# A change to a kernel

A Trainium2 kernel in raw Bass for eight cores. Each change is traced through the code before it is run; then its result is given, and at the end why.

## The inputs

From the reference program:

~~~python
kernel_name = 'mk_sandwich_d1_jaxref_1024_ff8ea4'
~~~

The reference program's inputs, by name, type and shape, before any split over the cores:

~~~text
L0_attn_x: float32 [2, 8192, 1024]
L0_attn_A_log: float32 [1024, 16]
L0_attn_W_B: float32 [16, 1024]
L0_attn_W_C: float32 [1024, 16]
L0_attn_D_skip: float32 [1024]
L0_attn_log_dt: float32 [1024]
L0_attn_W_in: float32 [2048, 1024]
L0_attn_b_in: float32 [2048]
L0_attn_W_out: float32 [1024, 1024]
L0_attn_b_out: float32 [1024]
L0_attn_ln_g: float32 [1024]
L0_attn_ln_b: float32 [1024]
L0_ffn_w1: float32 [4096, 1024]
L0_ffn_conv_w: float32 [4096, 1, 3]
L0_ffn_conv_b: float32 [4096]
L0_ffn_w2: float32 [1024, 4096]
~~~

## The kernel

This version passes the check below. Parts that the changes do not touch are left out, as marked.

~~~python
import numpy as np
import concourse.bass as bass
import concourse.mybir as mybir
from concourse.bass_utils import run_bass_kernel_spmd
F32 = mybir.dt.float32
BF16 = mybir.dt.bfloat16
F16 = mybir.dt.float16
F8 = mybir.dt.float8e4
I8 = mybir.dt.int8
AF = mybir.ActivationFunctionType
ALU = mybir.AluOpType
AXX = mybir.AxisListType.X
# ... lines 13 to 15 left out
TOWN = L // QPC
TLOC = TOWN + 2
KD = D // 128
# ... lines 19 to 30 left out
TC = 410
NTC = 5
NOWN = NTC
RUNS = [None] * NOWN + [(4 * i, 4 * i + 4) for i in range(12)]
NRUN = len(RUNS)
ROWT = TLOC + 127
# ... lines 37 to 48 left out
CHUNK_AT = {i + 1: v for i, v in RUN_AT.items() if v >= NOWN}
CHUNK_AT[0] = NOWN
STAT_AT = {i + 1: v for i, v in RUN_AT.items() if v < NOWN}
SEQ = [0, 1, 2, NOWN] + [RUN_AT[i] for i in sorted(RUN_AT)]
# ... lines 53 to 58 left out
BANK5 = [("stat", 1), ("stat", 2), ("chunk", NOWN)]
# ... lines 60 to 92 left out
class Signal:
# ... lines 94 to 98 left out
    def up(self, *key, by=1):
        self.n += by
        self.found[key] = self.n
        self.found["end"] = self.n
        return self.sem, by
    def dma(self, *key):
        return self.up(*key, by=16)
    def at(self, *key):
        return self.sem, self.known.get(key, 1)
    def last(self):
        return self.sem, self.n
    def end(self):
        return self.sem, self.known.get("end", 1)
# ... lines 112 to 115 left out
def write_program(known):
    nc = bass.Bass("TRN2", target_bir_lowering=False)
    signals = {}
    def sig(name):
        if name not in signals:
            signals[name] = Signal(nc, name, known)
        return signals[name]
    def DT(n, sh, dt=F32, kind="ExternalInput"):
        return nc.dram_tensor(n, sh, dt, kind=kind).ap()
    d_xo = DT("xo", [TLOC, D])
    d_xt = DT("xo_t", [128, KD * TLOC])
# ... lines 127 to 149 left out
    s_sz = nc.dram_tensor("s_sz", [D, TLOC], F32).ap()
    s_x2 = nc.dram_tensor("s_x2", [TLOC, D], F32).ap()
# ... lines 152 to 154 left out
    s_xm = nc.dram_tensor("s_xm", [S, TLOC], F32).ap()
# ... lines 156 to 170 left out
    def at(name, shape, dt_, size):
        addr = place[0]
        place[0] = (addr + size + 31) // 32 * 32
        return nc.alloc_sbuf_tensor_at(name, shape, dt_, offset=addr)
# ... lines 175 to 217 left out
    sb_xr = at("f_xr", [128, 2 * KD * 512], F32, 2 * KD * 512 * 4)
# ... lines 219 to 223 left out
    sb_xt = at("f_xt", [128, 2 * KD * TC], F32, 2 * KD * TC * 4)
    sb_ab = at("f_ab", [128, 4 * TC], F32, 4 * TC * 4)
    sb_mt = at("f_mt", [128, D], F32, D * 4)
    top = nc.sbuf_usable_end
    sb_o = over("f_o", [128, 3 * TC], F32, (top - 3 * TC * 4) // 32 * 32)
# ... lines 229 to 237 left out
    sb_xm32 = over("f_xm32", [80, TLOC], F32, zone4)
# ... lines 239 to 244 left out
    sb_xms = at("b_xms", [80, TLOC], BF16, TLOC * 2)
# ... lines 246 to 248 left out
    sb_y = at("b_y", [128, 3 * TC], F32, 3 * TC * 4)
    gst = (TC * 4 + 31) // 32 * 32
    gz_at = [gz_low, gz_low + gst] + [place[0] + i * gst for i in range(4)]
    place[0] = zone4 + 12288
    assert gz_at[-1] + TC * 4 <= place[0]
# ... lines 254 to 258 left out
    sb_gz = [over(f"b_gz{i}", [128, TC], F32, a) for i, a in enumerate(gz_at)]
    assert gz_at[-1] + TC * 4 <= top
# ... lines 261 to 309 left out
    VC = dict(ldt=0, gc=8, bc=16, binx=24, binz=32, dsk=40)
    def vc(name, i=0, n=1):
        return sb_vec.ap()[:, VC[name] + i:VC[name] + i + n]
    def wscale(i):
        return colw[:, 50 + i:51 + i]
    def capd(dram_ap, off, dims):
        return bass.AP(dram_ap.tensor, off, dims)
    def caps(h, off, dims):
        return bass.AP(h.ap().tensor, off, dims)
# ... lines 319 to 329 left out
    def c_over_s(h, width, off, n):
        return caps(h, off, [[width, 128], [0, S], [1, n]])
    def s_over_c(h, width, off, n):
        return caps(h, off, [[width, 128], [1, S], [0, n]])
    PIECES = ((0, 0, 0, 128), (1, 128, 0, 128), (2, 256, 0, 128), (3, 384, 102, 26))
    def run_x(v):
        if v < NOWN:
            h, o, w, step = ((sb_xt, 0, 2 * KD * TC, TC), (sb_xt, KD * TC, 2 * KD * TC, TC),
                             (sb_xu, 2 * TC, KD * XR // 2, XR // 2),
                             (sb_xt, 0, 2 * KD * TC, TC), (sb_xt, KD * TC, 2 * KD * TC, TC))[v]
            return h, o, w, TC, step
        return sb_xr, ((v + 1) % 2) * KD * 512, 2 * KD * 512, 512, 512
    def run_bank(v):
        return ps[3 + POS[v] % 2] if v else ps[0]
    def rawt_of(v):
# ... lines 345 to 350 stand in the diff
    DB_T, DB_V = sig("dskip_tensor"), sig("dskip_vector")
    ST_V = sig("stack_vector")
    NATLD = [sig(f"win_nat_loaded{k}") for k in range(KD)]
    SU_T, SU_V, SU_A, LATST = sig("setup_tensor"), sig("setup_vector"), sig("setup_scalar"), sig("logat_stored")
    XRLD = [sig("run_loaded0"), sig("run_loaded1")]
    RN_T, RN_V, RN_A = sig("run_tensor"), sig("run_vector"), sig("run_scalar")
    CH_T, Q_V = sig("chunk_tensor"), sig("q_vector")
    CO_V, CO_A = sig("cols_vector"), sig("cols_scalar")
    AB_T, AB_A = sig("abc_tensor"), sig("abc_scalar")
    XTLD, XN_V, XN_A = [sig(f"xt_loaded{k}") for k in range(NTC)], sig("norm_vector"), sig("norm_scalar")
    WRLD, WS_V, WS_A = [sig("wraw_loaded0"), sig("wraw_loaded1")], sig("wsplit_vector"), sig("wsplit_scalar")
    WR2LD = [sig(f"wraw2_loaded{k}") for k in range(3)]
    WM_V = sig("wscaled_vector")
    WI_T, WI_A, XZ = sig("win_tensor"), sig("win_scalar"), [sig(f"xz_stored{k}") for k in range(3)]
    LAB, P_A, G_T, G_V = [sig("logat_bc0"), sig("logat_bc1")], sig("p_scalar"), sig("g_tensor"), sig("g_vector")
    AM_T, AM_V, AMST, TOLD = sig("am_tensor"), sig("am_vector"), sig("am_stored"), sig("toep_loaded")
    Q_A, Q_T, XM_T, XM_V = sig("q_scalar"), sig("q_tensor"), sig("xmean_tensor"), sig("xmean_vector")
    XMST, XMLD, SH_T, SH_V = sig("xmean_stored"), sig("xmean_loaded"), sig("shift_tensor"), sig("shift_vector")
    BOLD, WO_V = sig("bout_loaded"), sig("bout_vector")
    GZLD, XNLD = [sig(f"gate_z_loaded{k}") for k in range(NGZ)], [sig("xown_loaded0"), sig("xown_loaded1")]
    GT_T, GT_V, GT_A = sig("gate_tensor"), sig("gate_vector"), sig("gate_scalar")
    LN_T, LN_V, LN_A, LN_G = sig("ln_tensor"), sig("ln_vector"), sig("ln_scalar"), sig("ln_gpsimd")
    X2ST, XQST = [sig("x2_stored0"), sig("x2_stored1")], [sig("xq_stored0"), sig("xq_stored1")]
    PKLD = [sig("wabs_loaded0"), sig("wabs_loaded1")]
    WQST = [sig("wq_stored0"), sig("wq_stored1")]
    W1LD = [sig(f"w1q_loaded{k}") for k in range(8)]
    WCKLD = [sig("wquant_loaded0"), sig("wquant_loaded1")]
    W1SLD = [sig("w1s_loaded0"), sig("w1s_loaded1")]
    W2LD = [sig(f"w2raw_loaded{k}") for k in range(4)]
    QW_G, F_G = sig("wquant_gpsimd"), sig("ffn1_gpsimd")
    QW_T, QW_V, QW_A = sig("wquant_tensor"), sig("wquant_vector"), sig("wquant_scalar")
    XQLD, X2LD = [sig("xq_loaded0"), sig("xq_loaded1")], [sig("x2res_loaded0"), sig("x2res_loaded1")]
    F_T, F_V, F_A = sig("ffn1_tensor"), sig("ffn1_vector"), sig("ffn1_scalar")
    K_T, K_V, K_A = sig("hquant_tensor"), sig("hquant_vector"), sig("hquant_scalar")
    H_T, H_V, H_A, H_G = sig("ffn2_tensor"), sig("ffn2_vector"), sig("ffn2_scalar"), sig("ffn2_gpsimd")
    OUT = [sig("out_stored0"), sig("out_stored1")]
    def sc(f, t, n=1):
        return sb_sc.ap()[:, f * NT + t:f * NT + t + n]
    RS4, NB4, NMU, AM, MX, KR, KK, RC = range(8)
    FB = 9 * NT
    def fcol(w, f, i=0, n=4):
        return sb_sc.ap()[:, FB + w * 24 + f * 4 + i:FB + w * 24 + f * 4 + i + n]
    def hcolumn(t, f, n=1):
        return sb_sc.ap()[:, FB + 120 + t * 4 + f:FB + 120 + t * 4 + f + n]
    statb = sb_sc.ap()[:, FB + 184:FB + 208]
    def tile_rows(t):
# ... lines 397 to 402 stand in the diff
    def ys(lo, k, c, n):
        o = k * XR + c
        return (xl if lo else xh)[:, o:o + n]
    def wz(lo, s, k):
        o = k * XR + s * 128
        return (xl if lo else xh)[:, o:o + 128]
    def y_slot(q):
        return sb_y.ap()[:, (q % 3) * TC:(q % 3) * TC + TC]
    def y_unit(lo, q):
        u, mo = divmod(q, KD)
        return ys(lo, mo, u * TC, TC)
    def item_bank(q):
        return ps[(4, 5, 7)[q % 3]][:, 0:TC]
    def wcc_of(c):
        return (sb_wca, sb_wcb)[c % 2].ap()
# ... lines 418 to 452 left out
    HQ = [(sb_hqx, 1024, XR, 16 * XR), (sb_hq1, 0, 256, KH * 128), (sb_hqx, 2304, XR, 16 * XR), (sb_hq3, 0, 256, KH * 128)]
    def hq_half(tt, half):
        h, o, row, width = HQ[tt % 4]
        return caps(h, o + half * 8 * row, [[width, 128], [row, 8], [1, 256]])
    def hq_of(tt, kh):
        h, o, row, width = HQ[tt % 4]
        return caps(h, o + (kh // 2) * row + (kh % 2) * 128, [[width, 128], [1, 128]])
    def w1_of(k, mh):
        o = (mh // 16 * 8 + k) * XROW + 2560 + (mh % 16) * 128
        return sb_w1q.ap()[:, o:o + 128]
    def w1s_of(k, g):
        o = (g // 4 % 2 * 8 + k) * 2048 + 1536 + (g % 4) * 128
        return sb_w1s.ap()[:, o:o + 128]
    def sync(e):
        for t, d in ((sb_vec, d_vec), (sb_la, d_alog)):
# ... lines 468 to 473 stand in the diff
        for j in range(2):
            s_wr(e, j)
        for t, d in ((sb_rev, d_rev), (sb_sh1, d_sh1), (sb_i01, d_i01), (sb_pcol, d_pcol), (sb_zc, d_zc), (sb_cw, d_cw),
                     (sb_hcol, d_hcol)):
            e.dma_start(out=t.ap(), in_=d).then_inc(*CONST.dma())
        e.dma_start(out=s_am[:, 0:128], in_=d_zpad).then_inc(*AMST.dma())
        e.wait_ge(*SU_V.at("lat"))
        for dc in range(KD):
            e.dma_start(out=capd(s_logat, dc * 128, [[D, S], [1, 128]]), in_=sb_lat.ap()[dc * 16:(dc + 1) * 16, :]
                        ).then_inc(*LATST.dma())
# ... lines 484 to 489 stand in the diff
                if LAST[j - 3] == i:
                    s_wr(e, j)
            e.wait_ge(*WI_A.at("out", i))
            e.dma_start(out=capd(s_sz, mi * 128 * TLOC + n * TC, [[TLOC, 128], [1, TC]]),
                        in_=sb_o.ap()[:, (i % 3) * TC:(i % 3) * TC + TC]).then_inc(*XZ[i % 3].dma(i))
            if i == AT_LAB or (i + 1 in AT_P and i + 1 > min(AT_P)):
                for s in AT_P[i + 1 if i != AT_LAB else min(AT_P)]:
                    if s == 0:
                        e.wait_ge(*LATST.end())
                        e.wait_ge(*XN_V.end())
                    elif s > 1:
                        e.wait_ge(*P_A.at(s - 2))
                    e.dma_start(out=sb_lab.ap()[:, (s % 2) * D:(s % 2) * D + D],
                                in_=capd(s_logat, s * D, [[1, 1], [0, 128], [1, D]])).then_inc(*LAB[s % 2].dma(s))
            if i == AT_AM:
                e.wait_ge(*AM_V.end())
                e.dma_start(out=s_am[:, 128:256], in_=sb_amt.ap()).then_inc(*AMST.dma())
                e.wait_ge(*AMST.end())
                e.dma_start(out=caps(sb_toep, 0, [[S * NQ, 128], [NQ, S], [1, NQ]]),
                            in_=capd(s_am, 0, [[1, 128], [256, S], [1, NQ]])).then_inc(*TOLD.dma())
            if i == AT_WCT:
                e.wait_ge(*XN_V.end())
                for g in range(3):
                    e.dma_start(out=sb_wc32.ap()[32 * g:32 * g + 16, :], in_=d_wct).then_inc(*WCTLD.dma())
            if i == AT_WSUM:
                e.wait_ge(*G_V.end())
                e.dma_start(out=sb_bo.ap(), in_=d_bout).then_inc(*BOLD.dma())
            if i == AT_TOEP:
                e.wait_ge(*XM_V.end())
                for g in range(4):
                    x = sb_xmt.ap()[32 * g:32 * g + 17, :]
                    src = bass.AP(x.tensor, x.offset + 1, [[4 * NQ, 16], [NQ, 4], [1, 128]])
                    e.dma_start(out=capd(s_xm, g * TLOC + 1, [[128, 16], [4 * TLOC, 4], [1, 128]]), in_=src
                                ).then_inc(*XMST.dma())
                x = sb_xmt.ap()
                for o, col in ((0, 0), (16 * 4 * NQ + 1, TOWN + 1)):
                    src = bass.AP(x.tensor, x.offset + o, [[32 * 4 * NQ, 4], [NQ, 4], [1, 1]])
                    e.dma_start(out=capd(s_xm, col, [[TLOC, 4], [4 * TLOC, 4], [1, 1]]), in_=src,
                                allow_slow_non_contiguous=True).then_inc(*XMST.dma())
                e.wait_ge(*XMST.end())
                for g in range(5):
                    e.dma_start(out=sb_xm32.ap()[16 * g:16 * g + 16, :], in_=s_xm).then_inc(*XMLD.dma())
# ... lines 532 to 536 left out
        for t in range(NT + 3):
            if 1 <= t <= NT:
                h = tile_rows(t - 1)
                e.wait_ge(*LN_A.at("x2", t - 1))
                e.dma_start(out=capd(s_x2, (t - 1) * 128 * D, [[D, h], [1, D]]),
                            in_=sb_y4.ap()[0:h, ((t - 1) % 2) * D:((t - 1) % 2) * D + D]).then_inc(*X2ST[(t - 1) % 2].dma(t - 1))
# ... lines 543 to 551 left out
            if t in (12, 14, 16, 17):
                e.wait_ge(*GT_T.at("mm", min(t - 1, 15) if t < 17 else 16))
                for j in ((t - 12) // 2 if t < 17 else 3, (t - 12) // 2 + 4 if t < 17 else 7):
                    e.dma_start(out=caps(sb_w1q, (j // 4) * 8 * XROW + 2560 + (j % 4) * 512, [[16 * XROW, 128], [XROW, KD], [1, 512]]),
                                in_=capd(s_wq, j * 512, [[NCK * 2048, 128], [DH, KD], [1, 512]])).then_inc(*W1LD[j].dma())
# ... lines 557 to 559 left out
        for t in range(16):
            if t > 1:
                e.wait_ge(*H_V.at("out", t - 2))
                e.dma_start(out=capd(d_out, (t - 2) * 128 * D, [[D, 128], [1, D]]),
                            in_=sb_x2t.ap()[:, (t % 2) * D:(t % 2) * D + D]).then_inc(*OUT[t % 2].dma(t - 2))
                e.wait_ge(*OUT[t % 2].last())
            e.dma_start(out=sb_x2t.ap()[:, (t % 2) * D:(t % 2) * D + D],
                        in_=capd(s_x2, (1 + t * 128) * D, [[D, 128], [1, D]])).then_inc(*X2LD[t % 2].dma(t))
            if t in (1, 5, 9):
                p = (t + 3) // 4
                e.wait_ge(*F_T.at("mm", p, KH - 1))
                if p == 1:
                    e.wait_ge(*XQST[0].at(6))
                    e.wait_ge(*LN_A.at("xq", 16))
                    e.dma_start(out=capd(s_xq, 6 * 128 * KD * WU + 128, [[KD * WU, 128], [WU, KD], [1, 2]]),
                                in_=caps(sb_xq16, 0, [[2 * KD, 128], [2, KD], [1, 2]])).then_inc(*XQST[1].dma(7))
                    e.wait_ge(*XQST[1].at(7))
                s_xqld(e, p + 1)
        for t in range(14, 16):
            e.wait_ge(*H_V.at("out", t))
            e.dma_start(out=capd(d_out, t * 128 * D, [[D, 128], [1, D]]),
                        in_=sb_x2t.ap()[:, (t % 2) * D:(t % 2) * D + D]).then_inc(*OUT[t % 2].dma(t))
        e.wait_ge(*OUT[0].end())
        e.wait_ge(*OUT[1].end())
# ... lines 584 to 589 stand in the diff
    def s_xt(e, n):
        h, o, w, _, step = run_x(n)
        e.dma_start(out=caps(h, o, [[w, 128], [step, KD], [1, TC]]),
                    in_=capd(d_xt, n * TC, [[KD * TLOC, 128], [TLOC, KD], [1, TC]])).then_inc(*XTLD[n].dma())
    def wr_slot(j):
        return j % 2 if j < 8 else (j - 8) % 3
    def wr_of(j):
        return sb_wr2.ap() if wr_slot(j) == 2 else sb_wr.ap()[:, wr_slot(j) * D:wr_slot(j) * D + D]
    def wr_loaded(j):
        return (WRLD if j < 8 else WR2LD)[wr_slot(j)].at(j)
    def s_wr(e, j):
        if j > 1:
            e.wait_ge(*WS_V.at(j - 2))
        e.dma_start(out=wr_of(j), in_=d_win[8 + j]).then_inc(*WRLD[j % 2].dma(j))
    def s_gz(e, q):
# ... lines 605 to 614 left out
        e.dma_start(out=sb_gz[q % NGZ].ap(), in_=capd(s_sz, mo * 128 * TLOC + u * TC, [[TLOC, 128], [1, TC]])
                    ).then_inc(*GZLD[q % NGZ].dma(q))
    def s_xown(e, t):
        h = tile_rows(t)
        e.dma_start(out=sb_xn.ap()[0:h, (t % 2) * D:(t % 2) * D + D],
                    in_=capd(d_xo, t * 128 * D, [[D, h], [1, D]])).then_inc(*XNLD[t % 2].dma(t))
    def s_xqst(e, v):
        e.wait_ge(*LN_A.at("xq", min(4 + 2 * v, 15)))
        e.dma_start(out=s_xq[v * 128:v * 128 + 128, :], in_=sb_xqs.ap()).then_inc(*XQST[v % 2].dma(v))
    def s_xqld(e, p):
        c, n = 0, width(p)
        while c < n:
            v, o = divmod(128 * FIRST[p] + 2 - 384 + c, WU)
            m = min(WU - o, n - c)
            e.dma_start(out=caps(sb_xq, c, [[KD * WX, 128], [WX, KD], [1, m]]),
                        in_=capd(s_xq, v * 128 * KD * WU + o, [[KD * WU, 128], [WU, KD], [1, m]])).then_inc(*XQLD[p % 2].dma(p))
            c += m
    def tensor(e):
        e.wait_ge(*VECLD.end())
        e.wait_ge(*SU_V.at("dt"))
        e.matmul(ps[7][:, 0:8], ones_bc, dt[:, 0:8], start=True, stop=True).then_inc(*SU_T.up("dtsum"))
        t_sums(e)
        e.wait_ge(*SELLD.end())
        e.wait_ge(*SU_A.at("ln"))
# ... lines 639 to 644 stand in the diff
                e.matmul(ps[3 + jh][32 * g:32 * g + 32, :], sb_wbt.ap()[:, ic * 32:ic * 32 + 32],
                         sb_nat.ap()[:, ic * D + jh * 512:ic * D + jh * 512 + 512], start=ic < 4, stop=ic > 3,
                         tile_position=(0, 32 * g)).then_inc(*SU_T.up("mt"))
        e.wait_ge(*B5_V.at("stat", 0))
        for jc in range(KD):
# ... lines 650 to 656 stand in the diff
            t_run(e, v)
            t_stat(e, v)
        t_run(e, NOWN)
        t_ab(e, 1)
        for i, (mi, n) in enumerate(GROUPS):
            e.wait_ge(*WS_V.at(mi))
            if mi == 0:
                e.wait_ge(*XN_V.at("lo", n, 1))
            if i > 2:
                e.wait_ge(*WI_A.at("out", i - 3))
            for pi in range(3):
                for k in range(KD):
                    e.matmul(ps[i % 3][:, 0:TC], wz(pi == 1, mi % 3, k), xs(pi == 2, k, n * TC, TC),
                             start=pi == 0 and k == 0, stop=pi == 2 and k == KD - 1).then_inc(*WI_T.up(i))
            if i in AB_AT:
                t_ab(e, AB_AT[i])
# ... lines 673 to 686 left out
            if i == AT_DBC:
                e.wait_ge(*RN_V.end())
                for k in range(KD):
                    e.matmul(ps[3 + k // 4][:, (k % 4) * 128:(k % 4) * 128 + 128], col_bc(vc("dsk", k)), ident,
# ... lines 691 to 756 left out
        for half in range(2):
# ... lines 758 to 788 left out
    def t_item(e, q):
        u, mo = divmod(q, KD)
        c = u * TC
# ... lines 792 to 799 left out
        for pi in range(3):
            w = wxl if pi == 1 else wxh
            for k in range(KD):
                e.matmul(out, w[:, mo * D + k * 128:mo * D + k * 128 + 128], xs(pi == 2, k, c, TC),
# ... lines 804 to 806 left out
        e.matmul(out, sb_wcs.ap()[:, mo * 128:(mo + 1) * 128], sb_xms.ap()[:, c:c + TC], start=False, stop=True
                 ).then_inc(*GT_T.up("item", q))
    def t_wout(e, t, half):
        h = tile_rows(t)
        out = ps[(t % 2) * 2 + half][0:h, :]
        if half == 0:
            e.wait_ge(*GT_V.at("lo", tile_item(t)))
# ... lines 814 to 828 left out
        return sb_first.ap()
    def bank5_free(*key):
        return B5_V.at(*BANK5[BANK5.index(key) - 1])
    def t_xsum(e, v, w, out, stop, key):
        h, o, width_, n, step = run_x(v)
        for k in range(KD):
            g = k % 4
            e.matmul(out[32 * g:32 * g + 32, 0:n], w[:, k * 32:k * 32 + 32],
                     caps(h, o + k * step, [[width_, 128], [1, n]]), start=k < 4, stop=stop and k > 3,
                     tile_position=(0, 32 * g)).then_inc(*RN_T.up(key, v))
    def t_sqsum(e, v):
        n = run_x(v)[3]
        for k in range(KD):
            g = k % 4
            e.wait_ge(*RN_A.at("sq", v, k // 4))
# ... lines 844 to 850 stand in the diff
        if v == 0:
            t_xsum(e, 0, sb_mgz.ap(), ps[2], True, "x")
            return
        if POS[v] > 2:
            e.wait_ge(*RN_V.at("rawt", SEQ[POS[v] - 2]))
        e.wait_ge(*run_loaded(v))
        t_xsum(e, v, mg, run_bank(v), False, "x")
        t_sqsum(e, v)
    def t_stat(e, n):
        e.wait_ge(*(RN_V.at("rawt", n) if n else RN_V.at("sums")))
        if n == 1:
            e.wait_ge(*SU_V.at("m"))
        elif n > 1:
            e.wait_ge(*bank5_free("stat", n))
        for i, c, j, m in PIECES:
            e.matmul(ps[5][:, 8 * n + 2 * i:8 * n + 2 * i + 2], rawt_of(n)[:, c - j:c - j + 128], sb_sel.ap()[:, 16:18],
                     start=True, stop=True).then_inc(*SC_T.up(n))
    def t_own(e):
        e.wait_ge(*RN_V.at("rawt", NOWN - 1))
# ... lines 870 to 878 left out
    def t_c12(e):
# ... lines 880 to 883 left out
        for jc in range(KD):
            e.matmul(ps[5][:, 416:432], col_bc(vc("bc", jc)), sb_m.ap()[:, jc * 16:jc * 16 + 16], start=jc == 0,
                     stop=False).then_inc(*SH_T.up())
        for ic in range(KD):
            e.matmul(ps[5][:, 416:432], col_bc(vc("binx", ic)), sb_wbt.ap()[:, ic * 32:ic * 32 + 16], start=False,
                     stop=ic == KD - 1).then_inc(*SH_T.up("c12"))
    def t_shift(e):
        e.wait_ge(*CO_V.at("past"))
        for f in range(2):
            for j, (mat, c0) in enumerate(((sb_sh1.ap(), CPAST), (col_first(), CPAST - 1))):
                e.matmul(ps[5][:, 310 + f * NT:310 + (f + 1) * NT], mat, cc((R1, TM)[f], c0, c0 + NT),
                         start=j == 0, stop=j == 1).then_inc(*SH_T.up("xc"))
    def t_chunks(e, v):
        c0, c1 = RUNS[v]
        e.wait_ge(*RN_V.at("rawt", v))
        e.wait_ge(*bank5_free("chunk", v))
        for j in range(c1 - c0):
            e.matmul(ps[5][:, j * RV:j * RV + RV], rawt_of(v)[:, j * 128:j * 128 + 128],
# ... lines 902 to 907 stand in the diff
            for i, c, j, m in PIECES:
                o = f * 4 * NTC + n * 4 + i
                e.matmul(ps[6 + f][:, c:c + m], col_bc(sb_cab.ap()[:, o:o + 1]), ident[:, j:j + m],
                         start=True, stop=True).then_inc(*AB_T.up(n))
    def t_g(e, s):
        e.wait_ge(*P_A.at(s))
        if s == 0:
            e.wait_ge(*CO_V.at("u"))
            e.wait_ge(*AB_A.end())
        if s > 1:
            e.wait_ge(*G_V.at(s - 2))
        for dc in range(KD):
            e.matmul(ps[6 + s % 2][:, dc * 64:dc * 64 + 64], sb_p.ap()[:, (s % 2) * D + dc * 128:(s % 2) * D + dc * 128 + 128],
                     caps(sb_u, s * NC, [[S * NC, 128], [1, 64]]), start=True, stop=True).then_inc(*G_T.up(s))
    def t_q(e, q, h):
# ... lines 923 to 944 left out
    def t_rbc(e, p):
        last = FIRST[p] + TILES[p]
        e.wait_ge(*LN_V.at("rc", last))
        if p == 0:
            e.wait_ge(*GT_V.at("lo", NITEM - 1))
# ... lines 950 to 962 left out
    def t_ffn1_tile(e, p, g):
# ... lines 964 to 969 left out
        if p == 0:
            if g == 0:
                e.wait_ge(*GT_V.at("lo", NITEM - 1))
# ... lines 973 to 992 left out
    def t_kbc(e, p):
        e.wait_ge(*K_V.at("k", p))
        for i in range(TILES[p]):
            e.matmul(kbanks(p)[1][:, i * 128:i * 128 + 128], col_bc(fcol(p, 2, i, 1)), ident, start=True, stop=True
                     ).then_inc(*K_T.up("bc", p))
# ... lines 998 to 1015 left out
    def vector(e):
        e.memset(sb_one.ap(), 1.0).then_inc(*SU_V.up())
        e.memset(sb_cst.ap()[:, 0:1], -MAGIC).then_inc(*SU_V.up())
        e.memset(sb_cst.ap()[:, 1:2], -0.5).then_inc(*SU_V.up())
        e.memset(mg, 0.0).then_inc(*SU_V.up())
        e.memset(sb_sq1.ap(), 0.0).then_inc(*SU_V.up())
        e.memset(sb_first.ap(), 0.0).then_inc(*SU_V.up())
        e.wait_ge(*SU_V.last())
        e.memset(sb_first.ap()[0:1, 0:1], 1.0).then_inc(*SU_V.up())
        e.memset(sb_sq1.ap()[:, 17:18], INV1024).then_inc(*SU_V.up())
        e.memset(caps(sb_mg, 16, [[KD * 32, 128], [32, KD]]), INV1024).then_inc(*SU_V.up())
        e.memset(sb_mgz.ap(), 0.0).then_inc(*SU_V.up("zero"))
        e.memset(sb_rowt.ap()[:, TLOC:ROWT], 0.0).then_inc(*SU_V.up("pad"))
        e.wait_ge(*VECLD.end())
        e.wait_ge(*SU_A.at("dt"))
        e.tensor_scalar(dt[:, 0:8], dt[:, 0:8], 1e-4, 1.0, op0=ALU.max, op1=ALU.min).then_inc(*SU_V.up("dt"))
        e.wait_ge(*SU_V.last())
        e.tensor_scalar(dt[:, 8:16], dt[:, 0:8], -1.0, None, op0=ALU.mult).then_inc(*SU_V.up())
        e.wait_ge(*SU_V.last())
        e.wait_ge(*SU_A.at("ea"))
        for dc in range(KD):
            sl = la[:, dc * 16:(dc + 1) * 16]
            e.tensor_scalar(sl, sl, dt[:, 8 + dc:9 + dc], None, op0=ALU.mult).then_inc(*SU_V.up("la"))
        e.wait_ge(*SU_A.at("abar"))
        e.tensor_scalar(la, la, 1e-8, 1.0 - 1e-8, op0=ALU.max, op1=ALU.min).then_inc(*SU_V.up("clip"))
        e.wait_ge(*SU_T.at("dtsum"))
        e.tensor_reduce(dt[:, 16:17], ps[7][:, 0:8], axis=AXX, op=ALU.add).then_inc(*SU_V.up())
        e.wait_ge(*SU_V.last())
        e.tensor_scalar(dt[:, 16:17], dt[:, 16:17], INV1024 * INV1024, None, op0=ALU.mult).then_inc(*SU_V.up())
        v_rawt(e, 0, "sums")
# ... lines 1046 to 1051 stand in the diff
        e.wait_ge(*SU_T.at("m"))
        e.wait_ge(*RN_T.at("ones", 0))
        for jc in range(KD):
            e.tensor_scalar(mg[:, jc * 32:jc * 32 + 16], ps[5][:, jc * RV:jc * RV + 16], dt[:, 16:17], vc("gc", jc),
                            op0=ALU.mult, op1=ALU.mult).then_inc(*SU_V.up())
        e.wait_ge(*SU_V.last())
        e.tensor_copy(caps(sb_mgz, 0, [[KD * 32, 128], [32, KD], [1, 16]]), caps(sb_mg, 0, [[KD * 32, 128], [32, KD], [1, 16]])
# ... lines 1059 to 1067 stand in the diff
        v_rawt(e, 2)
        v_normlo(e, 0, 1)
        v_stat(e, 2)
        v_wlo(e, 0)
        v_rawt(e, 0)
        v_rawt(e, NOWN)
        v_norm(e, 1, 0)
        v_wlo(e, 1)
        v_norm(e, 1, 1)
        v_wlo(e, 2)
        for hh in range(2):
            v_normlo(e, 1, hh)
        for i, (mi, n) in enumerate(GROUPS):
            if i in CHUNK_AT:
                v_chunks(e, CHUNK_AT[i])
            if i in RUN_AT:
                v_rawt(e, RUN_AT[i])
# ... lines 1085 to 1090 left out
            if i in NORM_AT:
                v_norm(e, *NORM_AT[i])
# ... lines 1093 to 1109 left out
            if i == AT_DBC:
                e.tensor_tensor(sb_dsb.ap(), vc("dsk", 0, KD), vc("binx", 0, KD), op=ALU.mult).then_inc(*DB_V.up())
# ... lines 1112 to 1283 left out
    def v_rawt(e, v, key="rawt"):
        n = run_x(v)[3]
        e.wait_ge(*(RN_T.at("x", 0) if v == 0 and key == "rawt" else RN_T.at("sq", v, 1)))
        if v == 0 and key == "rawt":
            e.wait_ge(*SC_T.at(0))
            e.wait_ge(*RN_V.at("sums"))
            e.tensor_tensor(rawt_of(0), ps[2][:, 0:n], rawt_of(0), op=ALU.add).then_inc(*RN_V.up("rawt", 0))
            return
        if v > NOWN:
            e.wait_ge(*CH_T.at(v - 1))
        e.tensor_copy(rawt_of(v), run_bank(v)[:, 0:n]).then_inc(*(RN_V.up("rawt", v) if key == "rawt" else RN_V.up(key)))
# ... lines 1295 to 1346 left out
    def v_wlo(e, j):
        e.wait_ge(*WS_A.at(j))
        e.tensor_tensor(split_of(j, 1), wr3(j), split_of(j, 0), op=ALU.subtract).then_inc(*WS_V.up(j))
    def wr3(j):
        return wr_of(j).rearrange("p (k m) -> p k m", k=KD)
    def split_of(j, part):
        if j < 8:
            return caps((sb_xh, sb_xl)[part], (j % 3) * 128, [[KD * XR, 128], [XR, KD], [1, 128]])
        h = ((sb_wxh, sb_wxl) if j < 16 else (sb_woh, sb_wol))[part]
        return caps(h, (j % 8) * D, [[KD * D, 128], [128, KD], [1, 128]])
    def x_of(n, k):
        h, o, w, _, step = run_x(n)
        return caps(h, o + k * step, [[w, 128], [1, TC]])
    def ab_of(n, f):
        return sb_ab.ap()[:, (n % 2) * 2 * TC + f * TC:(n % 2) * 2 * TC + f * TC + TC]
# ... lines 1362 to 1376 stand in the diff
        if s == 0:
            e.wait_ge(*G_V.at("zero"))
        e.tensor_copy(caps(sb_cf, (s % 2) * 512 + 1, [[1024, 128], [64, KD], [1, 63]]),
                      caps(sb_a128, s, [[128, 128], [16, KD], [0, 63]])).then_inc(*G_V.up())
        e.wait_ge(*G_V.last())
        e.wait_ge(*G_T.at(s))
        e.tensor_tensor_scan(sb_h.ap()[:, s * 512:s * 512 + 512], cf, ps[6 + s % 2], 0.0, op0=ALU.mult, op1=ALU.add
                             ).then_inc(*G_V.up(s))
    def pk_of(c):
        return sb_pk.ap()[:, (c % 2) * 2048:(c % 2) * 2048 + 2048]
    def wck_of(c):
        return sb_wck[c % 4].ap()
    def mv(which, t):
        return sb_mv.ap()[:, which * 40 + 2 * t:which * 40 + 2 * t + 2]
    def v_stats(e, y, h, dest, t, sg, key):
# ... lines 1392 to 1397 left out
    def v_gate(e, q):
        e.wait_ge(*GZLD[q % NGZ].at(q))
        if q > 2:
            e.wait_ge(*GT_V.at("lo", q - 3))
# ... lines 1402 to 1404 left out
    def v_gatelo(e, q):
        e.wait_ge(*GT_A.at("hi", q))
        e.tensor_tensor(y_unit(1, q), y_slot(q), y_unit(0, q), op=ALU.subtract).then_inc(*GT_V.up("lo", q))
# ... lines 1408 to 1472 left out
    def v_h8(e, t):
        p = PASS_OF[t]
        i = t - FIRST[p]
        e.wait_ge(*(K_T.at("bc", p) if p else K_A.at("kbc", 0)))
        if t > 1:
            e.wait_ge(*K_A.at("hq", t - 2, 1))
        for half in range(2):
# ... lines 1480 to 1497 left out
        for half in range(2):
# ... lines 1499 to 1503 left out
        b = 4 + (t % 2) * 2
        rs = hcolumn(t, 0)
        x = sb_x2t.ap()[:, (t % 2) * D:(t % 2) * D + D]
        e.wait_ge(*H_A.at("x", t))
        e.scalar_tensor_tensor(x, pair(b), rs, x, op0=ALU.mult, op1=ALU.add).then_inc(*H_V.up("stt", t))
        H_V.found[("out", t)] = H_V.n
    def scalar(e):
        e.wait_ge(*VECLD.end())
        e.activation(dt[:, 0:8], vc("ldt", 0, 8), AF.Exp).then_inc(*SU_A.up("dt"))
        e.activation(la, la, AF.Exp).then_inc(*SU_A.up("ea"))
        a_sq(e, 0)
        e.wait_ge(*SU_V.at("la"))
        e.activation(la, la, AF.Exp).then_inc(*SU_A.up("abar"))
        e.wait_ge(*SU_V.at("clip"))
# ... lines 1518 to 1526 stand in the diff
        a_sq(e, NOWN)
        a_ab(e, 1)
        a_whi(e, 1)
        a_xn(e, 1, 0)
        a_whi(e, 2)
        a_sq(e, RUN_AT[0])
        a_xn(e, 1, 1)
        for i, (mi, n) in enumerate(GROUPS):
            e.wait_ge(*WI_T.at(i))
            if i > 2:
                e.wait_ge(*XZ[i % 3].at(i - 3))
            e.activation(sb_o.ap()[:, (i % 3) * TC:(i % 3) * TC + TC], ps[i % 3][:, 0:TC], AF.Silu, bias=vc("binz", mi)
                         ).then_inc(*WI_A.up("out", i))
            for j in range(3, NZ):
                if LAST[j - 3] == i:
                    a_whi(e, j)
            if i in SQ_AT:
                a_sq(e, SQ_AT[i])
# ... lines 1545 to 1614 left out
    def a_wsign(e, c):
# ... lines 1616 to 1618 left out
        e.activation(sb_wq8.ap()[:, (c % 2) * 1024:(c % 2) * 1024 + 1024], wcc_of(c), AF.Sign,
                     bias=sb_cst.ap()[:, 0:1], saturate=False).then_inc(*QW_A.up("tern", c))
# ... lines 1621 to 1623 left out
    def a_ln(e, t):
# ... lines 1625 to 1629 left out
        e.activation(sb_cc.ap()[0:h, :], y, AF.Identity, bias=sc(NMU, t)[0:h, :]).then_inc(*LN_A.up("c", t))
    def a_ln2(e, t):
        h, b = tile_rows(t), (t % 2) * D
        y = sb_y4.ap()[0:h, b:b + D]
        e.wait_ge(*LN_A.at("c", t))
        e.activation(y, y, AF.Identity, bias=sc(NB4, t)[0:h, :]).then_inc(*LN_A.up("x2", t))
    def a_quant(e, t):
        h = tile_rows(t)
        e.wait_ge(*LN_V.at("k", t))
        if t > 2:
            e.wait_ge(*LN_T.at("xq", t - 3))
        e.activation(sb_q.ap()[0:h, (t % 3) * D:(t % 3) * D + D], sb_cc.ap()[0:h, :], AF.Copy, scale=sc(KK, t)[0:h, :],
                     bias=HALF16).then_inc(*LN_A.up("q", t))
    def a_wabs(e, wi, c, ck, col):
        e.activation(ck, ck, AF.Abs, accum_out=colw[:, col:col + 1]).then_inc(*QW_A.up("absc", wi, c))
# ... lines 1645 to 1652 stand in the diff
                         caps(h, o + half * 4 * step, [[w, 128], [step, 4], [1, n]]), AF.Square
                         ).then_inc(*RN_A.up("sq", v, half))
    def a_cols(e, c0, c1, key):
        e.wait_ge(*CO_V.at("i1", key))
        e.activation(cc(R1, c0, c1), cc(V1, c0, c1), AF.Sqrt).then_inc(*CO_A.up())
        e.wait_ge(*CO_V.at("i2", key))
        e.activation(cc(V2, c0, c1), cc(V2, c0, c1), AF.Sqrt).then_inc(*CO_A.up(key))
    def a_whi(e, j):
        e.wait_ge(*wr_loaded(j))
        if 2 < j < 8:
            e.wait_ge(*WI_T.at(LAST[j - 3]))
        elif 7 < j < 16:
            if j == 8:
                e.wait_ge(*G_T.end())
                e.wait_ge(*QW_V.at("absc", NCK - 1))
            e.wait_ge(*WM_V.at(j))
        elif j == 16:
            e.wait_ge(*Q_T.end())
        e.activation(split_of(j, 0), wr3(j), AF.Copy).then_inc(*WS_A.up(j))
    def a_ab(e, n):
        e.wait_ge(*AB_T.at(n))
        if n > 1:
            e.wait_ge(*XN_V.at("x", n - 2, 1))
        for f in range(2):
            e.activation(ab_of(n, f), ps[6 + f][:, 0:TC], AF.Copy).then_inc(*AB_A.up(n))
# ... lines 1678 to 1684 stand in the diff
    def a_xq(e, t):
        h = tile_rows(t)
        e.wait_ge(*LN_T.at("xq", t))
        src = bass.AP(psq.tensor, psq.offset, [[8192, 128], [128, KD], [1, h]])
        if t == 0:
            e.wait_ge(*GT_T.at("item", NITEM - 1))
        if t < 4:
            m = 128 if t < 3 else 2
            e.activation(caps(sb_xq, t * 128, [[KD * WX, 128], [WX, KD], [1, m]]),
                         bass.AP(psq.tensor, psq.offset, [[8192, 128], [128, KD], [1, m]]), AF.Copy, bias=-HALF16
                         ).then_inc(*LN_A.up("xq" if t < 3 else "xqd", t))
        if t > 3 and t % 2 and t < 16:
            e.wait_ge(*XQST[(t - 5) // 2 % 2].at((t - 5) // 2))
        if 2 < t < 16:
            e.activation(caps(sb_xqs, (t + 1) % 2 * 128, [[KD * WU, 128], [WU, KD], [1, h]]), src, AF.Copy, bias=-HALF16
                         ).then_inc(*LN_A.up("xq", t))
        if t == 16:
            e.activation(caps(sb_xq16, 0, [[2 * KD, 128], [2, KD], [1, h]]), src, AF.Copy, bias=-HALF16
# ... lines 1703 to 1719 left out
    def a_silu(e, p, g):
        e.wait_ge(*F_V.at("conv", p, g))
        e.activation(hs_of(p, g), hs_of(p, g), AF.Silu, bias=cwb[:, 96 + g:97 + g]).then_inc(*F_A.up("silu", p, g))
# ... lines 1723 to 1730 left out
    def a_ffn1(e, p):
        for g in range(KH + 1):
# ... lines 1733 to 1746 left out
            if p == 1 and g < KH:
# ... lines 1748 to 1750 left out
                e.activation(sb_w2q.ap()[:, g * 1024:g * 1024 + 1024], wck_of(g), AF.Sign, bias=sb_cst.ap()[:, 0:1],
                             saturate=False).then_inc(*QW_A.up("tern2", g))
        a_abs(e, p, KH - 1)
    def a_kbc(e):
        n = COLS[0]
        e.wait_ge(*K_T.at("bc", 0))
# ... lines 1757 to 1762 left out
            for half in range(2):
                a_hcast(e, FIRST[p] + i, half)
            if i == 1:
                a_ffn2(e, AT_EDGE[p])
    def a_hcast(e, t, half):
        if t > 3:
            e.wait_ge(*H_T.at("mm", t - 4, 1))
        elif t == 0:
            e.wait_ge(*GT_T.at("mm", 9))
        e.wait_ge(*K_V.at("hk", t, half))
        e.activation(hq_half(t, half), h8_rows(t, half, [[1, 256]]), AF.Copy).then_inc(*K_A.up("hq", t, half))
    def a_ffn2(e, t):
        x = sb_x2t.ap()[:, (t % 2) * D:(t % 2) * D + D]
        e.wait_ge(*H_G.at("nb", t))
# ... lines 1777 to 1792 stand in the diff
            if v == NOWN + 3:
                g_stat(e, 3)
            if v == NOWN + 5:
                g_stat(e, 4)
        for c in range(NCK):
            if c < 2:
                e.wait_ge(*RN_T.end())
            else:
                e.wait_ge(*QW_V.at("absc", c - 2))
            e.dma_start(out=pk_of(c), in_=d_w1[:, c * 2048:c * 2048 + 2048]).then_inc(*PKLD[c % 2].dma(c))
        for j in range(8, 24):
            if j < 10:
                e.wait_ge(*WS_V.at(7))
            elif j == 10:
# ... lines 1807 to 1809 left out
            e.dma_start(out=wr_of(j), in_=d_win[j - 8] if j < 16 else d_wout[:, (j - 16) * D:(j - 15) * D]
                        ).then_inc(*WR2LD[wr_slot(j)].dma(j))
# ... lines 1812 to 1869 left out
    def g_run(e, v):
        e.dma_start(out=caps(sb_xr, ((v + 1) % 2) * KD * 512, [[2 * KD * 512, 128], [512, KD], [1, 512]]),
                    in_=capd(d_xr, RUNS[v][0] * 128, [[KD * NC * 128, 128], [NC * 128, KD], [1, 512]])
                    ).then_inc(*XRLD[(v + 1) % 2].dma(v))
    def g_stat(e, n):
        def stat(i):
            return caps(sb_st, 8 * n + i, [[8 * NTC, 128], [2, 4]])
        var, r1, t, nm = (sb_stt.ap()[:, 4 * i:4 * i + 4] for i in range(4))
        ca, cb = (sb_cab.ap()[:, f * 4 * NTC + 4 * n:f * 4 * NTC + 4 * n + 4] for f in range(2))
        root = caps(sb_cst, 1, [[2, 128], [0, 4]])
        e.wait_ge(*B5_V.at("stat", n))
        if n:
            e.wait_ge(*SC_G.last())
        e.tensor_scalar(nm, stat(0), -1.0, None, op0=ALU.mult).then_inc(*SC_G.up())
        e.wait_ge(*SC_G.last())
        e.tensor_tensor(var, nm, nm, op=ALU.mult).then_inc(*SC_G.up())
        e.wait_ge(*SC_G.last())
        e.tensor_tensor(var, stat(1), var, op=ALU.subtract).then_inc(*SC_G.up())
        e.wait_ge(*SC_G.last())
        e.tensor_scalar(r1, var, EPS, None, op0=ALU.add).then_inc(*SC_G.up())
        e.wait_ge(*SC_G.last())
        e.tensor_tensor(r1, r1, root, op=ALU.pow).then_inc(*SC_G.up())
        e.wait_ge(*SC_G.last())
        e.tensor_tensor(t, var, r1, op=ALU.mult).then_inc(*SC_G.up())
        e.wait_ge(*SC_G.last())
        e.tensor_tensor(t, t, r1, op=ALU.mult).then_inc(*SC_G.up())
        e.wait_ge(*SC_G.last())
        e.tensor_scalar(t, t, EPS, None, op0=ALU.add).then_inc(*SC_G.up())
        e.wait_ge(*SC_G.last())
        e.tensor_tensor(t, t, root, op=ALU.pow).then_inc(*SC_G.up())
        e.wait_ge(*SC_G.last())
        e.tensor_tensor(ca, r1, t, op=ALU.mult).then_inc(*SC_G.up())
        e.wait_ge(*SC_G.last())
        e.tensor_tensor(cb, nm, ca, op=ALU.mult).then_inc(*SC_G.up(n))
# ... lines 1904 to 1940 left out
    def g_cast(e, c):
# ... lines 1942 to 1947 left out
        e.dma_start(out=wcc_of(c), in_=d_w1[:, c * 1024:c * 1024 + 1024]).then_inc(*WCKLD[c % 2].dma("cast", c))
# ... lines 1949 to 1952 left out
    def g_caststore(e, c):
        e.wait_ge(*QW_A.at("tern", c))
        e.dma_start(out=s_wq[:, c * 1024:c * 1024 + 1024],
                    in_=sb_wq8.ap()[:, (c % 2) * 1024:(c % 2) * 1024 + 1024]).then_inc(*WQST[c % 2].dma(c))
    def g_w2sum(e, c):
        if c > 1:
            e.wait_ge(*QW_A.at("absc", 2, c - 2))
        e.dma_start(out=wcc_of(c), in_=d_w2[:, c * 1024:c * 1024 + 1024]).then_inc(*WCKLD[c % 2].dma("sum", c))
    def g_w2(e, c):
        e.dma_start(out=wck_of(c), in_=d_w2[:, c * 1024:c * 1024 + 1024]).then_inc(*W2LD[c % 4].dma(c))
# ... lines 1963 to 1974 left out
def host_inputs(inputs):
# ... lines 1976 to 2009 left out
    for core in range(8):
        b, q = divmod(core, QPC)
        t0 = q * TOWN
        xo = np.zeros((TLOC, D), np.float32)
        lo = max(t0 - 1, 0)
        hi = min(t0 + TOWN + 1, L)
        xo[lo - (t0 - 1): lo - (t0 - 1) + (hi - lo)] = x[b, lo:hi]
# ... lines 2017 to 2040 left out
~~~

## The check

Each version is built for the chip and then run in the instruction-level simulator with its race detector on. The run must end, and the outputs must be finite and agree with the reference within bounds. A version can fail by a data race, a semaphore race, a deadlock, NaN or inf, wrong values, a read of memory that it has not written, or a refusal by the build. The simulator fills memory that was never written with NaN and refuses most reads of bytes that still belong to an earlier tile.

## Change 1, to the kernel above

~~~diff
--- before.py
+++ after.py
@@ -345,6 +345,7 @@
         return sb_rowt.ap()[:, v * TC:v * TC + TC] if v < NOWN else sb_rawp.ap()
     def run_loaded(v):
         return XTLD[v].end() if v < NOWN else XRLD[(v + 1) % 2].at(v)
+    X0LD = [sig("x0_loaded0"), sig("x0_loaded1")]
     CONST, WCTLD = sig("const_loaded"), sig("wct_loaded")
     VECLD, SELLD = sig("vecs_loaded"), sig("sel_loaded")
     SC_T, SC_G, B5_V = sig("stat_tensor"), sig("stat_gpsimd"), sig("bank5_vector")
@@ -397,6 +398,8 @@
         return 128 if t < 16 else 2
     def tile_item(t):
         return min((128 * t + 127) // TC, NTC - 1) * KD + KD - 1
+    def xn_of(n, k):
+        return caps(sb_xr, k * TC, [[2 * KD * 512, 128], [1, TC]]) if n == 0 else x_of(n, k)
     def xs(lo, k, c, n):
         o = k * XR + TC + c
         return (xl if lo else xh)[:, o:o + n]
@@ -468,6 +471,7 @@
             e.dma_start(out=t.ap(), in_=d).then_inc(*VECLD.dma())
         for t, d in ((sb_wbt, d_wbt), (sb_sel, d_sel), (sb_id, d_id)):
             e.dma_start(out=t.ap(), in_=d).then_inc(*SELLD.dma())
+        s_half(e, 1)
         for ic in range(5):
             s_nat(e, ic)
         s_xt(e, 1)
@@ -484,6 +488,8 @@
         s_wr(e, 2)
         for n in range(3, NTC):
             e.wait_ge(*XN_V.at("lo", n - 3, 1))
+            if n == 3:
+                e.wait_ge(*RN_T.at("x", 0))
             s_xt(e, n)
         for i, (mi, n) in enumerate(GROUPS):
             for j in range(3, NZ):
@@ -584,6 +590,9 @@
     def w1s_load(e, j):
         e.dma_start(out=caps(sb_w1s, (j % 2) * 8 * 2048 + 1536, [[16 * 2048, 128], [2048, KD], [1, 512]]),
                     in_=capd(s_wq, j * 512, [[NCK * 2048, 128], [DH, KD], [1, 512]])).then_inc(*W1SLD[j % 2].dma(j))
+    def s_half(e, half):
+        e.dma_start(out=caps(sb_xt, half * 4 * TC, [[2 * KD * TC, 128], [TC, 4], [1, TC]]),
+                    in_=capd(d_xt, half * 4 * TLOC, [[KD * TLOC, 128], [TLOC, 4], [1, TC]])).then_inc(*X0LD[half].dma())
     def s_nat(e, ic):
         e.dma_start(out=sb_nat.ap()[:, ic * D:(ic + 1) * D], in_=d_wnat[:, ic * D:(ic + 1) * D]
                     ).then_inc(*NATLD[ic].dma())
@@ -639,6 +648,8 @@
         e.transpose(ps[6][:, 0:128], la, ident).then_inc(*SU_T.up("la"))
         t_stat(e, 0)
         for ic in range(KD):
+            if ic == 4:
+                t_ab(e, 0)
             e.wait_ge(*NATLD[ic].end())
             g = ic % 4
             for jh in range(2):
@@ -650,7 +661,6 @@
             e.wait_ge(*SU_V.at("mt", jc // 4))
             e.matmul(ps[5][:, jc * RV:jc * RV + RV], sb_mt.ap()[:, jc * 128:jc * 128 + 128], sb_sel.ap(),
                      start=True, stop=True).then_inc(*SU_T.up("m"))
-        t_ab(e, 0)
         e.wait_ge(*SU_V.at("mg"))
         t_run(e, 0)
         for v in range(1, 3):
@@ -844,7 +854,8 @@
             e.matmul(run_bank(v)[32 * g:32 * g + 32, 0:n], sb_sq1.ap(), sb_sq.ap()[:, k * 512:k * 512 + n],
                      start=False, stop=k > 3, tile_position=(0, 32 * g)).then_inc(*RN_T.up("sq", v, k // 4))
     def t_sums(e):
-        e.wait_ge(*run_loaded(0))
+        for half in range(2):
+            e.wait_ge(*X0LD[half].end())
         t_xsum(e, 0, mg, ps[0], False, "ones")
         t_sqsum(e, 0)
     def t_run(e, v):
@@ -902,6 +913,8 @@
                      sb_sel.ap(), start=True, stop=True).then_inc(*CH_T.up(v))
     def t_ab(e, n):
         e.wait_ge(*SC_G.at(n))
+        if n == 0:
+            e.wait_ge(*SU_V.at("lat"))
         if n:
             e.wait_ge(*AB_A.at(n - 1))
         for f in range(2):
@@ -1046,6 +1059,9 @@
         v_stat(e, 0)
         e.wait_ge(*SU_T.at("la"))
         e.tensor_copy(sb_lat.ap(), ps[6][:, 0:128]).then_inc(*SU_V.up("lat"))
+        for half in range(2):
+            e.wait_ge(*X0LD[half].end())
+        v_norm(e, 0, 0)
         e.wait_ge(*SU_T.at("mt"))
         for jh in range(2):
             e.tensor_copy(sb_mt.ap()[:, jh * 512:jh * 512 + 512], ps[3 + jh]).then_inc(*SU_V.up("mt", jh))
@@ -1059,9 +1075,6 @@
                       ).then_inc(*SU_V.up("mg"))
         e.tensor_copy(caps(sb_m, 0, [[KD * 16, 128], [16, KD], [1, 16]]),
                       bass.AP(psum.tensor, 5 * 512, [[4096, 128], [RV, KD], [1, 16]])).then_inc(*SU_V.up("m"))
-        e.wait_ge(*RN_T.at("x", 0))
-        v_norm(e, 0, 0)
-        v_rawt(e, 1)
         v_norm(e, 0, 1)
         v_stat(e, 1)
         v_normlo(e, 0, 0)
@@ -1362,15 +1375,15 @@
     def v_norm(e, n, hh):
         e.wait_ge(*AB_A.at(n))
         for k in range(4 * hh, 4 * hh + 4):
-            x = x_of(n, k)
-            e.scalar_tensor_tensor(x, x, vc("gc", k), ab_of(n, 0), op0=ALU.mult, op1=ALU.mult).then_inc(*XN_V.up())
+            x = xn_of(n, k)
+            e.scalar_tensor_tensor(x, x_of(n, k), vc("gc", k), ab_of(n, 0), op0=ALU.mult, op1=ALU.mult).then_inc(*XN_V.up())
             e.wait_ge(*XN_V.last())
             e.scalar_tensor_tensor(x, ab_of(n, 1), vc("gc", k), x, op0=ALU.mult, op1=ALU.add).then_inc(*XN_V.up("xk", n, k))
         XN_V.found[("x", n, hh)] = XN_V.n
     def v_normlo(e, n, hh):
         for k in range(4 * hh, 4 * hh + 4):
             e.wait_ge(*XN_A.at(n, k))
-            e.scalar_tensor_tensor(xs(1, k, n * TC, TC), x_of(n, k), vc("bc", k), xs(0, k, n * TC, TC),
+            e.scalar_tensor_tensor(xs(1, k, n * TC, TC), xn_of(n, k), vc("bc", k), xs(0, k, n * TC, TC),
                                    op0=ALU.add, op1=ALU.subtract).then_inc(*XN_V.up("lo", n, hh))
     def v_scan(e, s):
         cf = sb_cf.ap()[:, (s % 2) * 512:(s % 2) * 512 + 512]
@@ -1518,9 +1531,9 @@
         e.activation(la, la, AF.Ln).then_inc(*SU_A.up("ln"))
         e.wait_ge(*SU_A.last())
         e.activation(a128, la, AF.Exp, scale=128.0).then_inc(*SU_A.up("a128"))
-        a_sq(e, 1)
         a_ab(e, 0)
         a_xn(e, 0, 0)
+        a_sq(e, 1)
         a_sq(e, 2)
         a_whi(e, 0)
         a_xn(e, 0, 1)
@@ -1645,8 +1658,11 @@
         QW_A.found[("abs", wi)] = QW_A.n
     def a_sq(e, v):
         h, o, w, n, step = run_x(v)
-        e.wait_ge(*run_loaded(v))
+        if v:
+            e.wait_ge(*run_loaded(v))
         for half in range(2):
+            if v == 0:
+                e.wait_ge(*X0LD[half].end())
             if v:
                 e.wait_ge(*RN_T.at("sq", SEQ[POS[v] - 1], half))
             e.activation(caps(sb_sq, half * 4 * 512, [[KD * 512, 128], [512, 4], [1, n]]),
@@ -1678,7 +1694,7 @@
     def a_xn(e, n, hh):
         for k in range(4 * hh, 4 * hh + 4):
             e.wait_ge(*XN_V.at("xk", n, k))
-            e.activation(xs(0, k, n * TC, TC), x_of(n, k), AF.Identity, bias=vc("bc", k)).then_inc(*XN_A.up(n, k))
+            e.activation(xs(0, k, n * TC, TC), xn_of(n, k), AF.Identity, bias=vc("bc", k)).then_inc(*XN_A.up(n, k))
     def a_gatehi(e, q):
         e.wait_ge(*GT_V.at("gate", q))
         e.activation(y_unit(0, q), y_slot(q), AF.Copy).then_inc(*GT_A.up("hi", q))
@@ -1777,16 +1793,17 @@
         e.wait_ge(*X2LD[t % 2].at(t))
         e.activation(x, x, AF.Identity, bias=hcolumn(t, 1)).then_inc(*H_A.up("x", t))
     def gpsimd(e):
-        s_xt(e, 0)
+        s_half(e, 0)
         for ic in range(5, KD):
             s_nat(e, ic)
         s_xt(e, 2)
         g_stat(e, 0)
-        e.wait_ge(*XTLD[2].end())
-        for v in range(NOWN, NOWN + 2):
-            g_run(e, v)
-        for n in range(1, 3):
-            g_stat(e, n)
+        e.wait_ge(*XTLD[1].end())
+        g_run(e, NOWN + 1)
+        g_stat(e, 1)
+        e.wait_ge(*XN_V.at("lo", 0, 1))
+        g_run(e, NOWN)
+        g_stat(e, 2)
         for v in range(NOWN + 2, NRUN):
             e.wait_ge(*RN_T.at("sq", v - 2, 1))
             g_run(e, v)
~~~

### Trace

1. Hunks in order.
- `X0LD`: two new semaphores for the two halves of run 0.
- `xn_of`: for n=0 the normalized x sits in `sb_xr` at column k*TC. Other n keep `x_of`.
- sync: `s_half(e, 1)` is added, and `s_xt(3)` also waits for `RN_T.at("x", 0)`.
- `s_half`: loads four k-blocks of `d_xt` into `sb_xt` slot 0.
- tensor: `t_ab(e, 0)` moves from after the m matmuls to `ic == 4`. `t_sums` waits on X0LD. `t_ab(0)` also waits for `SU_V` "lat".
- vector: X0LD waits and `v_norm(e, 0, 0)` come after "lat". Removed further down are the wait `RN_T.at("x", 0)`, `v_norm(e, 0, 0)` and `v_rawt(e, 1)`.
- `v_norm`, `v_normlo`, `a_xn`: use `xn_of`.
- scalar: `a_sq(e, 1)` moves after `a_xn(e, 0, 0)`, and `a_sq` takes X0LD for v=0.
- gpsimd: `s_half(e, 0)` replaces `s_xt(e, 0)`. `g_run` of NOWN and NOWN+1 is reordered around `g_stat` 1 and 2.

2. Half loads. Half 0 fills columns 0 to 4*410-1 and half 1 fills 4*410 to 8*410-1 of slot 0. The DRAM offset is half*4*TLOC. Together they equal the old `s_xt(0)`. Each semaphore counts one DMA, 16. The readers `a_sq(0)`, `t_sums` and vector all wait for X0LD. No printed wait on `XTLD[0]` remains: `run_loaded(0)` is used by neither `a_sq` at v=0 nor `t_sums`, and `t_run(0)` returns before reaching it.

3. Does the new home in `sb_xr` fit and stay intact? The largest column is 7*410+409 = 3279, below 4096, so it lies inside slot 0. Slot index (v+1)%2 gives 0 for v=5 (NOWN) and 1 for v=6. `g_run(e, NOWN)` waits for `XN_V.at("lo", 0, 1)`. Vector issues that after `v_normlo(0,0)`, and each normlo block waits for `XN_A`, so ScalarE's reads of the same blocks are over too. Slot 1 takes v=6 and does not touch these columns.

4. Can `s_xt(3)` overwrite raw run 0 too early? Slot 0 of `sb_xt` is read by `a_sq(0)`, by the "ones" matmuls, by `t_xsum` "x" and by both halves of `v_norm`. The added wait `RN_T.at("x", 0)` covers the last PE read. "lo" for n=0 covers VectorE, and `t_sqsum` had already waited on `a_sq(0)`.

5. Is there a cycle around the early `t_ab(0)`? It needs `SC_G.at(0)`, hence `v_stat(0)`, hence `t_stat(0)`, which stands before the ic loop. It also needs "lat", which vector issues before `v_norm(0,0)`. ScalarE reaches `a_ab(0)` after "a128", which hangs only on setup. Vector then gets `AB_A` and finishes `v_norm(0,0)`. Tensor goes on with ic 4 to 7, whose loads gpsimd issued before `g_stat(0)`. No cycle is seen.

6. Banks 6 and 7 under the early `t_ab(0)`. Bank 7 held "dtsum", read by `tensor_reduce`. Bank 6 held the "la" transpose, read by the "lat" copy. VectorE increments `SU_V` for the reduce, then waits for it before the scaling op, all ahead of "lat". The SU_V wait therefore covers both reads, and the Trainium skill's rule on bank × quadrant collisions (PSUM page) is met.

7. The removed block in vector. Old text:
`e.wait_ge(*RN_T.at("x", 0))`, `v_norm(e, 0, 0)`, `v_rawt(e, 1)`.
The first protected in-place normalization; the write now goes to `sb_xr`, so that wait is not needed here. `v_norm(0,0)` reappears earlier. Where does `v_rawt(e, 1)` reappear? The other vector hunk adds only the X0LD waits and `v_norm`. The remaining calls are `v_rawt(e, 0, "sums")`, `v_rawt(e, 2)`, `v_rawt(e, 0)`, `v_rawt(e, NOWN)` and `v_rawt(e, RUN_AT[i])`.

8. Might RUN_AT hold 1? `SEQ = [0, 1, 2, NOWN] + [RUN_AT[i] ...]` lists run 1 ahead of RUN_AT as a fixed early run. Tensor runs 1 and 2 in `for v in range(1, 3)`. The passing code called `v_rawt` for 1 explicitly, just as for 0, 2 and NOWN. So RUN_AT holds 3, 4 and the later chunk runs. The body of `v_stat` is left out, but the passing text had the explicit call beside `v_stat(e, 1)`. Nothing printed evacuates run 1 after the change.

9. Consequence at the wait. `t_stat(1)` does `e.wait_ge(*RN_V.at("rawt", 1))`. `at` returns `self.known.get(key, 1)`. The key ("rawt", 1) is never put into `found`, so the value is 1. The first RN_V increment is "sums", so RN_V >= 1 holds long before. The wait does not hang; it is empty. The left-out lines 112 to 115 might check for missing keys, which the printed code does not show.

10. What `t_stat(1)` reads: `rawt_of(1)` = `sb_rowt[:, 410:820]`, as four pieces of 128 columns at 410+0, 128, 256 and 282. The writers of `sb_rowt` are the pad memset `[:, TLOC:ROWT]` (from column 2050, since five tiles of 410 fill TLOC) and `v_rawt` for v in 0 to 4, each on its own 410 columns. Columns 410 to 819 have no writer left. The PE takes them as stationary operand against `sb_sel[:, 16:18]` into `ps[5]`, so the unwritten bytes are consumed on every schedule. `v_stat(1)`, `g_stat(1)` and `t_ab(1)` would then carry NaN into tile 1.

11. Does another failure come earlier? `t_run(NOWN)` is at POS 3 and waits for "rawt" of SEQ[1]=1, also empty now. It rewrites bank 4, which no longer has a run 1 reader, so no conflict follows. In PE order `t_stat(1)` precedes it. `a_sq(1)` after `a_xn(0,0)` still precedes the PE's need without a cycle.

12. Weighing. The relocation of tile 0, the half loads and the early `t_ab(0)` close. The lost `v_rawt(e, 1)` is certain on every schedule. Because a missing key defaults to 1, the expected symptom is not a hang but `t_stat(1)` reading 410 columns of `sb_rowt` that nothing has written. NaN in the statistics of tile 1 would be the next symptom of the same read. The forecast is a read of never-written memory.

Verdict before the run: it reads memory that it has not written, or goes out of bounds (chance of passing: 3 in 100).

### Result

The version read memory that it had not written, or went out of bounds.

~~~text
RuntimeError: Attempt to read data for sbuf tensor f_rowt_46 (id: 22) accessed memory that's uninitialized
~~~

## Trying a fix

Steps 7 to 10 found this fault. The message's `f_rowt_46` is the tensor behind `rawt_of`: with `v_rawt(e, 1)` deleted, columns 410 to 819 have no writer when `t_stat(1)` reads them. The repair restores that call before `v_stat(e, 1)`, after the "mt" copies have emptied bank 4.

~~~diff
--- before.py
+++ after.py
@@ -1076,4 +1076,5 @@
         e.tensor_copy(caps(sb_m, 0, [[KD * 16, 128], [16, KD], [1, 16]]),
                       bass.AP(psum.tensor, 5 * 512, [[4096, 128], [RV, KD], [1, 16]])).then_inc(*SU_V.up("m"))
+        v_rawt(e, 1)
         v_norm(e, 0, 1)
         v_stat(e, 1)
~~~

The copy fills run 1's columns and registers ("rawt", 1), so `t_stat(1)` and `t_run(NOWN)` wait for a real count again. Its own wait needs `a_sq(1)`, which follows `a_xn(0, 0)`; the blocks that call needs come from the earlier `v_norm(e, 0, 0)`, so no cycle closes. The wait on "x" is not needed for the separate output. What remains is a second fault in left-out layout or in the reordered `sb_xr` loads, which the printed waits make unlikely. Chance of passing: 86 in 100.

The patched version passed the check.

The run confirms that restoring the call closes the fault and that no second fault shows in the simulator; the patched version was not run on a chip. The patch cures it: the bytes and the count come back together. It gives up no part of the change: the half loads, the early `t_ab(e, 0)` and the moved tile 0 stay, though no run tested them one by one.

## Why change 1 failed

The deciding rule, that memory never written may as a rule not be read, comes from the check. Before the change the explicit `v_rawt(e, 1)` ahead of `v_stat(e, 1)` supplied both the bytes and the count that `t_stat(e, 1)` waits for. A chip would be harmed too (not run): the code would compute tile 1's mean and variance from whatever those SBUF bytes held.

The trace in hindsight. The forecast was right. Step 7 decided it by listing the calls left in vector; step 9 showed why the wait passes instead of hanging, and step 10 that run 1's columns lose their only writer. The recount agrees: 410+282+128 = 820, and 7*410+409 = 3279 is below 4096. One detail is false: step 5 says that gpsimd issued the loads for ic 4 to 7, but sync issues ic 4 (`for ic in range(5)`) and gpsimd only 5 to 7; sync issues it with no semaphore wait printed in the diff's lines ahead of it, so no cycle follows from the slip. Step 8 inferred from `SEQ` that RUN_AT lacks 1, its definition being left out; the result supports that. Step 9 left open whether lines 112 to 115 check for missing keys; the result shows that the build let the version through to the read. The patched version keeps the moved tile 0, the half loads and the early `t_ab(e, 0)`, and its pass bears out the conclusions of steps 2 to 6 for the simulator only.

To carry over. When a reordering deletes a block of calls and re-adds some elsewhere, check each deleted call off against its new place; where a wait on an unrecorded key falls back to 1, as `at` does here, a lost producer need not show as a hang: here it showed as an unwritten read, and over bytes that had been written before, the reader could instead take stale values.
